# A change to a kernel

A Trainium2 kernel in raw Bass for eight cores. Each change is traced through the code before it is run; then its result is given, and at the end why.

## The inputs

From the reference program:

~~~python
kernel_name = 'mk_seq_preln_d1_jaxref_1024_330d30'
def setup_inputs(seed: int = 0):
    np.random.seed(seed)
    _w = jnp.asarray
    def _L0_attn_setup():
        import jax, jax.numpy as jnp
        import numpy as np
        KEY_DIM = 64
        key = jax.random.key(seed)
        ks = jax.random.split(key, 5)
        B, N, D, H, K, V = (2, 2048, 1024, 16, 64, 64)
        scale = 0.02
        return {'x': jax.random.normal(ks[0], (B, N, D), dtype=jnp.float32), 'query_proj': jax.random.normal(ks[1], (H, K, D), dtype=jnp.float32) * scale, 'key_proj': jax.random.normal(ks[2], (D, K), dtype=jnp.float32) * scale, 'value_proj': jax.random.normal(ks[3], (D, V), dtype=jnp.float32) * scale, 'output_proj': jax.random.normal(ks[4], (D, H, V), dtype=jnp.float32) * scale}
    _L0_attn_in = _L0_attn_setup()
    def _L0_ffn_setup():
        import jax, jax.numpy as jnp
        import numpy as np
        D_MODEL = 1024
        M = 64
        INNER = 16
        key = jax.random.key(seed)
        ks = jax.random.split(key, 9)
        def init(k, shape, fan_in):
            bound = 1.0 / np.sqrt(fan_in)
            return jax.random.uniform(k, shape, jnp.float32, -bound, bound)
        x = jax.random.normal(ks[0], (16, 4096, D_MODEL), dtype=jnp.float32)
        Win = init(ks[1], (D_MODEL, M), D_MODEL)
        bin_ = init(ks[2], (M,), D_MODEL)
        W1 = init(ks[3], (M, INNER), 1)
        b1 = init(ks[4], (M, INNER), 1)
        W2 = init(ks[5], (M, INNER), INNER)
        b2 = init(ks[6], (M,), INNER)
        Wout = init(ks[7], (M, D_MODEL), M)
        bout = init(ks[8], (D_MODEL,), M)
        return {'x': x, 'Win': Win, 'bin_': bin_, 'W1': W1, 'b1': b1, 'W2': W2, 'b2': b2, 'Wout': Wout, 'bout': bout}
    _L0_ffn_in = _L0_ffn_setup()
    _d = {
        "L0_attn_x": _L0_attn_in["x"],
        "L0_attn_query_proj": _L0_attn_in["query_proj"],
        "L0_attn_key_proj": _L0_attn_in["key_proj"],
        "L0_attn_value_proj": _L0_attn_in["value_proj"],
        "L0_attn_output_proj": _L0_attn_in["output_proj"],
        "L0_ffn_Win": _L0_ffn_in["Win"],
        "L0_ffn_bin_": _L0_ffn_in["bin_"],
        "L0_ffn_W1": _L0_ffn_in["W1"],
        "L0_ffn_b1": _L0_ffn_in["b1"],
        "L0_ffn_W2": _L0_ffn_in["W2"],
        "L0_ffn_b2": _L0_ffn_in["b2"],
        "L0_ffn_Wout": _L0_ffn_in["Wout"],
        "L0_ffn_bout": _L0_ffn_in["bout"],
    }
    _x0 = _d["L0_attn_x"]
    _d["L0_attn_x"] = jax.random.normal(jax.random.fold_in(jax.random.key(seed), 1), (4, 4096, 1024), dtype=_x0.dtype)
    del _x0
    return _d
~~~

## The kernel

This version passes the check below. Parts that the changes do not touch are left out, as marked.

~~~python
import contextlib
import numpy as np
import ml_dtypes
import concourse.bass as bass
import concourse.mybir as mybir
from concourse.bass_utils import run_bass_kernel_spmd
from concourse.alu_op_type import AluOpType as ALU
F32 = mybir.dt.float32
BF16 = mybir.dt.bfloat16
AF = mybir.ActivationFunctionType
D = 1024
DCH = 8
NOWN = 2048
NFULL = 4096
NHP = 8
NK = 4
NTW = 512
NTILES = 32
NSLAB = 8
OTILES = 16
EPS = 1e-5
NPT = 8
SEGS = [(0, hp, 4 * sl, 4 * sl + 4) for sl in range(2) for hp in range(4)]
SEGS += [(0, hp, 0, 8) for hp in range(4, NHP)]
SEGS += [(0, hp, 4 * sl, 4 * sl + 4) for sl in range(2, NSLAB) for hp in range(NHP)]
SEGS += [(k, hp, 0, 32) for k in range(1, NK) for hp in range(NHP)]
SEG_AT = [0]
for _k, _hp, _a, _b in SEGS:
    SEG_AT.append(SEG_AT[-1] + _b - _a)
NG = SEG_AT[-1]
SEG_OF = [s for s in range(len(SEGS)) for _ in range(SEG_AT[s + 1] - SEG_AT[s])]
LAST = NK - 1
GROUPS = [[4 * b + t for t in range(4)] for b in range(LAST)] + [[12, 13], [14, 15]]
GROUP_OF = {t: gi for gi, ts in enumerate(GROUPS) for t in ts}
def last_part(s):
    return SEGS[s][3] == 32
def queries_of(s):
    k, i, a, b = SEGS[s]
    return [("Q", k, c) for c in ([i] if k < LAST else [2 * (i % 4), 2 * (i % 4) + 1])]
def pv_at(s, r):
    d = 1 if SEGS[s][0] == 0 else 2
    if r < d:
        return []
    if r < 3 * d:
        return list(range(3 * (r - d), 3 * (r - d) + 3))
    return [2 * r, 2 * r + 1]
def phase_a_order():
    def q(k, *chunks):
        return [("Q", k, c) for c in chunks]
    o = [("V", 0, 0)] + q(0, 1, 2, 3) + [("K", 1, 0), ("V", 1, 0)] + q(0, 4, 5, 6, 7)
    for s in range(2, NSLAB):
        o += [("K", s, 0), ("V", s, 0)]
    return o + q(1, *range(NHP))
def output_parts(b):
    op = [[("op", 4 * b + t, h) for h in range(2)] for t in range(4)]
    fo = [("fo", 4 * b + t, h) for t in range(4) for h in range(2)]
    return op + [[], [("s2", b, 0)], fo[0:4], fo[4:8]]
# ... lines 58 to 74 left out
USES = phase_a_order() + later_order()
USE_NO = {u: n for n, u in enumerate(USES)}
def slab_buf(s):
    return s if s < 4 else 4 if s % 2 == 0 else 0
def heads_moved(n):
    k = 8 * LAST
    return 16 * (n // 2 + 1) if n < k else 16 * (k // 2) + 32 * ((n - k) // 2 + 1)
AHEAD = [4, 4, 4, 3, 2, 0]
AHEAD_1 = [4, 4, 2, 1, 0, 0]
class Dry:
    def wait_ge(self, *a, **k):
        return self
    then_inc = matmul = transpose = tensor_copy = tensor_scalar = tensor_tensor = wait_ge
    scalar_tensor_tensor = bn_stats = bn_aggr = wait_ge
SLOT = 92
SCORES = 22
SWITCH = 20
HALF = 12
PIECE = 22
PE_LAG = 25
DVE_LAG = 40
TR_LAG = 6
def pace(pe_side, dve_side):
# ... lines 98 to 100 left out
    def note(name, value, later=0):
        at[name, value] = now[0] + later
        if name in ("trd", "otd"):
            moves.append((name, value - 1))
    def ok(need, lag):
        return all(v <= 0 or at.get((name, v), 1 << 30) <= now[0] - lag for name, v in need)
# ... lines 107 to 109 left out
    def run(which, gen, where):
        counts[where][now[0]] = counts[where].get(now[0], 0) + 1
        head[which] = next(gen, None)
    def force(want, where):
        n = 0
        while not ok(want, -TR_LAG):
            mm = [("smd", v) for name, v in want if name == "sev"]
            if not ok(mm, 0) and ok(head["pe"], -TR_LAG):
                run("pe", pe, "pe" + where)
                n += 1
            else:
                assert head["dve"] is not None and ok(head["dve"][0], -TR_LAG), (now, head)
                run("dve", dve, "dve" + where)
        return n
    pe_lag = dve_lag = 0
    for g in range(-2, NG + 1):
        now[0] = g
        forced = 0
        if g + 2 < NG:
            s = SEG_OF[g + 2]
            mc = SEGS[s][2] + g + 2 - SEG_AT[s]
            want = [("sev", USE_NO.get(q, -1) + 1) for q in queries_of(s)]
            want.append(("sev", USE_NO.get(("K", mc // 4, 0), -1) + 1))
            if g == -2:
                want.append(("sev", USE_NO["V", 0, 0] + 1))
# ... lines 135 to 141 left out
        if g < 0 or g >= NG:
            continue
        s = SEG_OF[g]
        halves = pv_at(s, g - SEG_AT[s])
        forced += force([("sev", USE_NO["V", (SEGS[s][2] + h // 2) // 4, 0] + 1) for h in halves], "_v")
        pe_lag = min(pe_lag + PIECE * forced, PE_LAG)
        t = SCORES + HALF * len(halves) + (SWITCH if halves or forced else 0)
        switch = 0 if halves or forced else SWITCH
        while head["pe"] is not None and ok(head["pe"], 1):
            if pe_lag + t + switch + PIECE - SLOT > PE_LAG:
                break
            run("pe", pe, "pe")
            t += switch + PIECE
            switch = 0
        pe_lag = max(0, pe_lag + t - SLOT)
        room = SLOT + (0 if g + 1 in SEG_AT else DVE_LAG)
        while head["dve"] is not None and ok(head["dve"][0], 1) and dve_lag + head["dve"][1] <= room:
            dve_lag += head["dve"][1]
            run("dve", dve, "dve")
        dve_lag = max(0, dve_lag - SLOT)
    return counts, moves
def build_nc():
    nc = bass.Bass("TRN2", target_bir_lowering=False)
    x_own = nc.dram_tensor("x_own", [NOWN, D], F32, kind="ExternalInput").ap()
    x_oth = nc.dram_tensor("x_oth", [NOWN, D], F32, kind="ExternalInput").ap()
    wq_d = nc.dram_tensor("wq", [NHP, 128, DCH * 128], F32, kind="ExternalInput").ap()
    wk_d = nc.dram_tensor("wk", [128, DCH * 64], F32, kind="ExternalInput").ap()
    wv_d = nc.dram_tensor("wv", [128, DCH * 64], F32, kind="ExternalInput").ap()
    wp_d = nc.dram_tensor("wp", [128, DCH * D], F32, kind="ExternalInput").ap()
    win_d = nc.dram_tensor("win2", [128, DCH * 128], F32, kind="ExternalInput").ap()
    wout_d = nc.dram_tensor("wout2", [128, D], F32, kind="ExternalInput").ap()
    w1p_d = nc.dram_tensor("w1p", [128, 8], F32, kind="ExternalInput").ap()
    b1p_d = nc.dram_tensor("b1p", [128, 8], F32, kind="ExternalInput").ap()
    w2p_d = nc.dram_tensor("w2p", [128, 8], F32, kind="ExternalInput").ap()
    bin2_d = nc.dram_tensor("bin2", [128, 1], F32, kind="ExternalInput").ap()
    b2h_d = nc.dram_tensor("b2h", [128, 1], F32, kind="ExternalInput").ap()
    bout_d = nc.dram_tensor("boutbc", [128, D], F32, kind="ExternalInput").ap()
    ident_d = nc.dram_tensor("ident", [128, 128], BF16, kind="ExternalInput").ap()
    out_d = nc.dram_tensor("out", [NOWN, D], F32, kind="ExternalOutput").ap()
    xo_r = x_own.rearrange("(t p) d -> t p d", p=128)
    xt_r = x_oth.rearrange("(t p) d -> t p d", p=128)
    out_r = out_d.rearrange("(t p) d -> t p d", p=128)
    def xtile(i):
        return xo_r[i] if i < OTILES else xt_r[i - OTILES]
    st = contextlib.ExitStack()
    with st:
        def sbuf(name, shape, dt):
            return st.enter_context(nc.sbuf_tensor(name, shape, dt))
        def psum(name, shape):
            return st.enter_context(nc.psum_tensor(name, shape, F32))
        def sem(name):
            return st.enter_context(nc.semaphore("sem_" + name))
        wqb = sbuf("wqb", [128, NHP, DCH, 128], BF16)
        xtra = sbuf("xtra", [128, 4, D], F32)
        wpb = xtra[:, :, :].rearrange("p t d -> p (t d)").bitcast(BF16).rearrange("p (c d) -> p c d", d=D)
        wkb = sbuf("wkb", [128, DCH, 128], BF16)
        wvb = sbuf("wvb", [128, DCH, 64], BF16)
        winb = sbuf("winb", [128, DCH, 128], BF16)
        woutb = sbuf("woutb", [128, D], BF16)
        identb = sbuf("identb", [128, 128], BF16)
        boutbc = sbuf("boutbc_s", [128, D], F32)
        ones1 = sbuf("ones1", [1, 128], F32)
        w1p = sbuf("w1p_s", [128, 8], F32)
        b1p = sbuf("b1p_s", [128, 8], F32)
        b1adj = sbuf("b1adj", [128, 8], F32)
        w2p = sbuf("w2p_s", [128, 8], F32)
        bin2 = sbuf("bin2_s", [128, 1], F32)
        b2h = sbuf("b2h_s", [128, 1], F32)
        mhalf = sbuf("mhalf", [128, 1], F32)
        lnst = sbuf("lnst", [128, 4, 12], F32)
        lnmv = sbuf("lnmv", [128, 4, 2], F32)
        lnve = sbuf("lnve", [128, 4, 1], F32)
        rstd = sbuf("rstd", [128, 4, 1], F32)
        k2t = sbuf("k2t", [128, NFULL], BF16)
        vab = sbuf("vab", [128, 32, 65], BF16)
        r1t = sbuf("r1t", [128, 5, DCH, NTW], BF16)
        qt = sbuf("qt", [128, 2, NHP, NTW], BF16)
        ot = sbuf("ot", [128, 2, NHP, NTW], BF16)
        ptu = sbuf("ptu", [128, NPT, 1024], BF16)
        xbuf = sbuf("xbuf", [128, 4, D], F32)
        r1u = sbuf("r1u", [128, 4, D], BF16)
        oacc = sbuf("oacc", [128, NHP, 2, 260], F32)
        zrec = sbuf("zrec", [128, 2, 2, 4, 1], F32)
# ... lines 225 to 231 left out
        warm = sbuf("warm", [128, 1], F32)
        r2t = r1t[:, 4]
        sps = [psum("spa", [128, 1024]), psum("spb", [128, 1024])]
        obk = psum("ob", [128, 1024])
# ... lines 236 to 238 left out
        small = sem("small_loads")
        xl = [sem(f"xload{q}") for q in range(4)]
        xol = [sem(f"xload_pool{q}") for q in range(4)]
        xtl = [sem(f"xtra_load{q}") for q in range(4)]
        wkl, wvl, wpl, winl, woutl = (sem(n + "_load") for n in ("wk", "wv", "wp", "win", "wout"))
        wql = [sem(f"wq_load{c}") for c in range(NHP)]
        boutl = sem("bout_load")
# ... lines 246 to 248 left out
        veps = sem("var_eps")
        rsd = sem("rstd_set")
        bad = sem("bout_added")
        b1s = sem("b1adj_set")
        bns = sem("bn_stats")
        agg = sem("ln_aggr")
        nrm = sem("normed")
        sev = sem("side_evac")
        oev = sem("o_evac")
# ... lines 258 to 277 left out
        wkd = sem("wk_doubled")
        ptr = sem("first_transposed")
        pta = sem("first_transposes_moved_act")
        ptv = sem("first_transposes_moved_dve")
        kmm = sem("first_k_mm")
        kev = sem("first_k_evac")
        qmm = sem("first_q_mm")
        qev = sem("first_q_evac")
        pvd = sem("pv_mm")
        trl = [sem(f"tile_transposed{q}") for q in range(4)]
        otl = [sem(f"heads_transposed{q}") for q in range(2)]
        def wait_x(e, li):
            if 4 <= li < 8:
                e.wait_ge(xtl[li - 4], 16)
            elif li >= NTILES + 4:
                e.wait_ge(xol[li % 4], 16 * ((li - NTILES) // 4))
            else:
                e.wait_ge(xl[li % 4], 16 * (li // 4 + (li < 4)))
        def xt(li):
            return xtra[:, li - 4, :] if 4 <= li < 8 else xbuf[:, li % 4, :]
        def wait_ev(e, n):
            if n >= 0:
                e.wait_ge(sev, n + 1)
        kbank = [sps[1][:, 512:640], obk[:, 0:128]]
        qbank = [obk[:, 512 + 128 * i:640 + 128 * i] for i in range(3)] + [sps[1][:, 0:128]]
        def pe_side(te, note):
            for n, (kind, a, b) in enumerate(USES):
                bank = side[n % 2]
                free = ("sev", n - 1)
                if kind == "K":
                    yield [free, ("trd", 4 * a + 4)]
                    wait_ev(te, n - 2)
                    for q in range(4):
                        te.wait_ge(trl[q], 16 * a)
                    for j in range(DCH):
                        if j:
                            yield []
                        r = te.matmul(bank[:], wkb[:, j, :], r1t[:, slab_buf(a), j, :],
                                      start=(j == 0), stop=(j == DCH - 1))
                elif kind == "V":
                    yield [free]
                    if a == 0:
                        te.wait_ge(wvl, 16)
                    wait_ev(te, n - 2)
                    for sl in range(4):
                        if sl:
                            yield []
                        for j in range(DCH):
                            r = te.matmul(bank[:, sl * 64:(sl + 1) * 64],
                                          r1t[:, slab_buf(a), j, sl * 128:(sl + 1) * 128],
                                          wvb[:, j, :], start=(j == 0), stop=(j == DCH - 1))
                elif kind == "Q":
                    yield [free, ("onr", 8 * (a - 2) + b + 1 if a >= 2 else 0)]
                    if a == 0:
                        te.wait_ge(wql[b], 16)
                    wait_ev(te, n - 2)
                    for j in range(DCH):
                        if j:
                            yield []
                        r = te.matmul(bank[:], wqb[:, b, j, :], r1t[:, a, j, :],
                                      start=(j == 0), stop=(j == DCH - 1))
                elif kind == "ot":
                    yield [free, ("onr", 8 * a + b + 1)]
                    wait_ev(te, n - 2)
                    te.wait_ge(onr, 8 * a + b + 1)
                    view = bank[:, :].bitcast(BF16)
                    for c in range(4):
                        r = te.transpose(view[:, c * 128:(c + 1) * 128], on[:, b % 2, c, :], identb[:])
                elif kind in ("op", "oq"):
                    blk, t = a // 4, a % 4
                    heads = NHP if kind == "op" else NHP - 2
                    done = 8 * blk + ({12: 3, 14: 6}[a // 2 * 2] if blk == LAST else NHP - 1)
                    yield [free, ("otd", done + 1)]
                    if a == 0 and b == 0:
                        te.wait_ge(wpl, 16)
                    wait_ev(te, n - 2)
                    te.wait_ge(otl[done % 2], heads_moved(done))
                    te.wait_ge(otl[1 - done % 2], heads_moved(done - 1))
                    for c in range(heads):
                        if c:
                            yield []
                        r = te.matmul(bank[:], ot[:, blk % 2, c, t * 128:(t + 1) * 128],
                                      wpb[:, c, b * 512:(b + 1) * 512],
                                      start=(c == 0), stop=(c == heads - 1))
                elif kind == "s2":
                    li = NTILES + GROUPS[a][-1]
                    yield [free, ("trd", li + 1)]
                    if a == 0:
                        te.wait_ge(winl, 16)
                    wait_ev(te, n - 2)
                    for t in GROUPS[a]:
                        te.wait_ge(trl[t % 4], 16 * ((NTILES + t) // 4))
                    for j in range(DCH):
                        if j:
                            yield []
                        w = 128 * len(GROUPS[a])
                        r = te.matmul(bank[:, 0:w], winb[:, j, :], r2t[:, j, 0:w],
                                      start=(j == 0), stop=(j == DCH - 1))
                else:
                    gi, t = GROUP_OF[a], a % 4
                    yield [free, ("g2c", gi + 1)]
                    if a == 0 and b == 0:
                        te.wait_ge(woutl, 16)
                    wait_ev(te, n - 2)
                    te.wait_ge(g2c, gi + 1)
                    r = te.matmul(bank[:], g2b[:, t * 128:(t + 1) * 128],
                                  woutb[:, b * 512:(b + 1) * 512], start=True, stop=True)
                r.then_inc(smd, 1)
                note("smd", n + 1)
        def pv_half(te, s, h):
            k, hp, a, b = SEGS[s]
            n = SEG_AT[s + 1] - SEG_AT[s]
            i, hd = h // 2, h % 2
            g = SEG_AT[s] + i
            for c in range(4):
                r = te.matmul(osum[:, hd, c * 65:(c + 1) * 65],
                              ptu[:, g % NPT, hd * 512 + c * 128:hd * 512 + (c + 1) * 128],
                              vab[:, a + i, :], start=(i == 0 and c == 0), stop=(i == n - 1),
                              skip_group_check=True)
            if h == 2 * n - 1:
                r.then_inc(pvd, 1)
        def ln_stats_a(v, li):
            q = li % 4
            wait_x(v, li)
            v.bn_stats(lnst[:, q, 0:6], xt(li)[:, 0:512])
        def ln_stats_b(v, li):
            q = li % 4
            v.bn_stats(lnst[:, q, 6:12], xt(li)[:, 512:1024]).then_inc(bns, 1)
            v.wait_ge(bns, li + 1)
            v.bn_aggr(lnmv[:, q, :], lnst[:, q, :]).then_inc(agg, 1)
        def ln_stats(v, li):
            ln_stats_a(v, li)
            ln_stats_b(v, li)
        def ln_norm(v, li):
            q = li % 4
            v.wait_ge(rsd, li + 1)
            if 4 <= li < 8:
                v.wait_ge(ptr, li - 3)
            elif li >= 8:
                v.wait_ge(trl[q], 16 * (li // 4 - 1))
            v.tensor_scalar(r1u[:, q, :], xt(li), lnmv[:, q, 0:1], rstd[:, q, :],
                            op0=ALU.subtract, op1=ALU.mult).then_inc(nrm, 1)
        def dve_side(v, note):
            stats = norms = 4
            late = []
            for n, (kind, a, b) in enumerate(USES):
                ahead = [4 * u[1] + (AHEAD[d] if u[1] > 1 else AHEAD_1[d])
                         for d, u in enumerate(USES[n:n + 6]) if u[0] == "K"]
                while ahead and norms < max(ahead):
                    if stats <= min(norms + 1, NTILES - 1):
                        yield [], 70
                        ln_stats_a(v, stats)
                        yield [], 90
                        ln_stats_b(v, stats)
                        stats += 1
                        note("agg", stats)
                    else:
                        yield [("agg", norms + 1)], 82
                        ln_norm(v, norms)
                        norms += 1
                        note("trd", norms, TR_LAG)
                bank = side[n % 2]
                yield [("smd", n + 1)], 42 if kind in ("V", "ot") else 70
                v.wait_ge(smd, n + 1)
                if kind == "K":
                    v.tensor_copy(k2t[:, a * 512:(a + 1) * 512], bank[:]).then_inc(sev, 1)
                elif kind == "V":
                    v.tensor_copy(vab[:, 4 * a:4 * a + 4, 0:64],
                                  bank[:, 0:256].rearrange("p (m d) -> p m d", d=64)).then_inc(sev, 1)
                elif kind == "Q":
                    v.tensor_copy(qt[:, a % 2, b, :], bank[:]).then_inc(sev, 1)
                elif kind == "ot":
                    i, q0 = b % 4, 256 * (b // 4)
                    v.tensor_copy(ot[:, a % 2, 2 * i:2 * i + 2, q0:q0 + 256],
                                  bank[:, :].bitcast(BF16)[:, 0:512].rearrange("p (c t) -> p c t", c=2)
                                  ).then_inc(sev, 1)
                elif kind in ("op", "oq"):
                    t = a % 4
                    if b == 0:
                        wait_x(v, NTILES + a)
                    xh = xbuf[:, t, b * 512:(b + 1) * 512]
                    v.tensor_tensor(xh, xh, bank[:], op=ALU.add).then_inc(sev, 1)
                elif kind == "s2":
                    w = 128 * len(GROUPS[a])
                    v.tensor_copy(s2sb[:, 0:w], bank[:, 0:w]).then_inc(sev, 1)
                else:
                    t = a % 4
                    xh = xbuf[:, t, b * 512:(b + 1) * 512]
                    v.tensor_tensor(xh, xh, bank[:], op=ALU.add).then_inc(sev, 1)
                    note("sev", n + 1)
                    yield [], 70
                    v.wait_ge(sev, n + 1)
                    if a == 0 and b == 0:
                        v.wait_ge(boutl, 16)
                    v.tensor_tensor(xh, xh, boutbc[:, b * 512:(b + 1) * 512], op=ALU.add).then_inc(bad, 1)
# ... lines 473 to 492 left out
                if kind == "s2":
                    f = 16 * a
                    v.wait_ge(sev, n + 1)
                    for p in range(8):
# ... lines 497 to 499 left out
                        v.tensor_scalar(z, s2sb[:, 0:w], w1p[:, p:p + 1], b1adj[:, p:p + 1],
                                        op0=ALU.mult, op1=ALU.add).then_inc(ffn, 1)
                        yield [], 60
                        v.wait_ge(ffn, f + 2 * p + 1)
                        v.tensor_scalar(hh, z, 0.0, w2p[:, p:p + 1], op0=ALU.max,
                                        op1=ALU.mult).then_inc(ffn, 1)
                        if p:
                            yield [], 75
# ... lines 508 to 519 left out
        def run(gen, n):
            for _ in range(n):
                next(gen, None)
        block = st.enter_context(nc.Block())
        @block.tensor
        def _(te):
# ... lines 526 to 528 left out
            for step in range(5):
                if step < 4:
                    te.wait_ge(nrm, step + 1)
                    if step >= 2:
                        te.wait_ge(pta, step - 1)
                    view = side[step % 2][:, :].bitcast(BF16)
                    for j in range(DCH):
                        r = te.transpose(view[:, j * 128:(j + 1) * 128],
                                         r1u[:, step, j * 128:(j + 1) * 128], identb[:])
                    r.then_inc(ptr, 1)
                i = step - 1
                if i < 0:
# ... lines 541 to 560 left out
            for g in range(-2, NG):
# ... lines 562 to 565 left out
                if g + 2 < NG:
# ... lines 567 to 569 left out
                    if r == 0 and s > 0:
                        wait_ev(te, max(USE_NO.get(q, -1) for q in queries_of(s)))
                    if s == 0:
                        te.wait_ge(kev, min(r + 2, 4))
                    elif k == 0 and hp == 0 and (a + r) % 4 == 0:
                        wait_ev(te, USE_NO["K", (a + r) // 4, 0])
# ... lines 576 to 588 left out
                else:
                    te.wait_ge(ex, g + 1)
                run(gen, counts["pe_v"].get(g, 0))
                if g >= 0:
                    s = SEG_OF[g]
                    k, hp, a, b = SEGS[s]
                    for h in pv_at(s, g - SEG_AT[s]):
                        if h == 0 and s > 0:
                            before = SEGS[s - 1]
                            if before[0] == 0:
                                te.wait_ge(oev, s)
                            else:
                                te.wait_ge(onr, 8 * before[0] + before[1] + 1)
                        if k == 0 and hp == 0 and h % 8 == 0:
                            wait_ev(te, USE_NO["V", (a + h // 2) // 4, 0])
                        pv_half(te, s, h)
                run(gen, counts["pe"].get(g, 0))
            run(gen, 1 << 20)
            wait_ev(te, USE_NO["ot", LAST, NHP - 1])
            for t in GROUPS[-1]:
                for h in range(2):
                    for c in (NHP - 2, NHP - 1):
                        r = te.matmul(sps[t % 2][:, h * 512:(h + 1) * 512],
                                      ot[:, LAST % 2, c, t % 4 * 128:(t % 4 + 1) * 128],
                                      wpb[:, c, h * 512:(h + 1) * 512], start=(c == NHP - 2),
                                      stop=(c == NHP - 1))
                r.then_inc(opt, 1)
            for n, t in enumerate(GROUPS[-1]):
                te.wait_ge(xad, n + 1)
                for h in range(2):
                    te.matmul(sps[t % 2][:, h * 512:(h + 1) * 512], ones1[:],
                              boutbc[0:1, h * 512:(h + 1) * 512], start=True, stop=False)
                te.wait_ge(nrm, NTILES + t + 1)
                view = side[n][:, :].bitcast(BF16)
                for j in range(DCH):
                    r = te.transpose(view[:, j * 128:(j + 1) * 128], r1u[:, t % 4, j * 128:(j + 1) * 128],
                                     identb[:])
                r.then_inc(rtt, 1)
            te.wait_ge(rta, 1)
            te.wait_ge(rtv, 1)
            for j in range(DCH):
                r = te.matmul(obk[:, 0:256], winb[:, j, :], r2t[:, j, 256:512],
                              start=(j == 0), stop=(j == DCH - 1))
            r.then_inc(s2t, 1)
            te.wait_ge(g2c, len(GROUPS))
# ... lines 634 to 638 left out
        def o_out(v, s):
# ... lines 640 to 646 left out
            if last_part(s):
# ... lines 648 to 656 left out
                r = v.tensor_tensor(on[:, n % 2].rearrange("p c (h e) -> p h c e", h=2),
                                    src[:, :, :, 0:64], zrec[:, n % 2].to_broadcast([128, 2, 4, 64]),
                                    op=ALU.mult)
                r.then_inc(onr, 1)
        @block.vector
        def _(v):
            ln_stats(v, 0)
            ln_stats(v, 1)
            ln_norm(v, 0)
            ln_norm(v, 1)
            ln_stats(v, 2)
            ln_norm(v, 2)
            ln_stats(v, 3)
            ln_norm(v, 3)
            v.wait_ge(ptr, 4)
            v.tensor_copy(r1t[:, 0, :, 384:512],
                          side[1][:, :].bitcast(BF16).rearrange("p (j t) -> p j t", t=128)).then_inc(ptv, 1)
            v.wait_ge(qmm, 1)
            v.tensor_copy(qt[:, 0, 0, 0:384], obk[:, 512:896]).then_inc(qev, 1)
            v.wait_ge(qmm, 2)
            v.tensor_copy(qt[:, 0, 0, 384:512], qbank[3]).then_inc(qev, 1)
            gen = dve_side(v, lambda *a: None)
            next(gen)
            for g in range(-2, NG + 1):
                run(gen, counts["dve_s"].get(g, 0))
                if g > 0 and g in SEG_AT:
                    o_out(v, SEG_AT.index(g) - 1)
                if g == SEG_AT[32]:
                    v.wait_ge(small, 16 * 5)
                    v.scalar_tensor_tensor(b1adj[:], w1p[:], bin2[:], b1p[:], op0=ALU.mult, op1=ALU.add)
                run(gen, counts["dve_v"].get(g, 0))
                run(gen, counts["dve"].get(g, 0))
            run(gen, 1 << 20)
            for n, t in enumerate(GROUPS[-1]):
                li = NTILES + t
                v.wait_ge(opt, n + 1)
                v.tensor_tensor(xbuf[:, t % 4, :], xbuf[:, t % 4, :], sps[t % 2][:], op=ALU.add).then_inc(xad, 1)
                v.wait_ge(xad, n + 1)
                ln_stats(v, li)
                ln_norm(v, li)
            v.wait_ge(rtt, 2)
            v.tensor_copy(r2t[:, :, 384:512], side[1][:, :].bitcast(BF16).rearrange("p (j t) -> p j t", t=128)
                          ).then_inc(rtv, 1)
            for p in range(8):
                v.wait_ge(rel, p + 1)
                dst = g2b[:, 256:512] if p == 7 else gacc[p % 2][:, 0:256]
                if p == 0:
                    v.tensor_scalar(dst, zt[p % 4], w2p[:, p:p + 1], b2h[:], op0=ALU.mult,
                                    op1=ALU.add).then_inc(gtl, 1)
                else:
                    v.wait_ge(gtl, p)
                    v.scalar_tensor_tensor(dst, zt[p % 4], w2p[:, p:p + 1], gacc[(p + 1) % 2][:, 0:256],
                                           op0=ALU.mult, op1=ALU.add).then_inc(g2c if p == 7 else gtl, 1)
            for t in GROUPS[-1]:
                for h in range(2):
                    v.wait_ge(fot, 2 * (t - GROUPS[-1][0]) + h + 1)
                    xh = xbuf[:, t % 4, h * 512:(h + 1) * 512]
                    v.tensor_tensor(xh, xh, sps[t % 2][:, h * 512:(h + 1) * 512], op=ALU.add).then_inc(oad, 1)
        @block.scalar
        def _(sc):
            sc.wait_ge(wset, 1)
            sc.activation(warm[:], warm[:], AF.Exp)
            sc.wait_ge(wkl, 16)
            sc.activation(wkb[:, :, 64:128], wkb[:, :, 0:64], AF.Copy).then_inc(wkd, 1)
            for step in range(5):
                if step < 3:
                    sc.wait_ge(ptr, step + 1)
                    sc.activation(r1t[:, 0, :, step * 128:(step + 1) * 128],
                                  side[step % 2][:, :].bitcast(BF16).rearrange("p (j t) -> p j t", t=128),
                                  AF.Copy).then_inc(pta, 1)
                i = step - 1
                if i >= 0:
                    sc.wait_ge(kmm, i + 1)
                    sc.activation(k2t[:, i * 128:(i + 1) * 128], kbank[i % 2], AF.Copy).then_inc(kev, 1)
            for g in range(NG):
                sc.wait_ge(smm, g + 1)
                sc.activation(ptu[:, g % NPT, :], sps[g % 2][:], AF.Exp, scale=0.125).then_inc(ex, 1)
            sc.wait_ge(rtt, 1)
            sc.activation(r2t[:, :, 256:384], side[0][:, :].bitcast(BF16).rearrange("p (j t) -> p j t", t=128),
                          AF.Copy).then_inc(rta, 1)
            sc.wait_ge(s2t, 1)
            for p in range(8):
                if p >= 4:
                    sc.wait_ge(gtl, p - 3)
                sc.activation(zt[p % 4], obk[:, 0:256], AF.Relu, bias=b1adj[:, p:p + 1],
                              scale=w1p[:, p:p + 1]).then_inc(rel, 1)
            for n, t in enumerate(GROUPS[-1]):
                sc.wait_ge(oad, 2 * n + 2)
                sc.dma_start(out_r[t][:, 512:1024], xbuf[:, t % 4, 512:1024]).then_inc(osa, 16)
            sc.wait_ge(osa, 32)
        def rstd_of(e, li):
            q = li % 4
            e.wait_ge(agg, li + 1)
            e.tensor_scalar(lnve[:, q, :], lnmv[:, q, 1:2], EPS, None, op0=ALU.add).then_inc(veps, 1)
            e.wait_ge(veps, li + 1)
            e.tensor_tensor(rstd[:, q, :], lnve[:, q, :], mhalf[:], op=ALU.pow).then_inc(rsd, 1)
        @block.gpsimd
        def _(e):
            e.dma_start(wkb[:, :, 0:64], wk_d.rearrange("p (j m) -> p j m", m=64)).then_inc(wkl, 16)
            e.dma_start(wqb[:, 0], wq_d[0].rearrange("p (j m) -> p j m", m=128)).then_inc(wql[0], 16)
            e.memset(warm[:], 0.0).then_inc(wset, 1)
            e.memset(mhalf[:], -0.5)
            e.memset(ones1[:], 1.0)
            e.memset(vab[:, :, 64:65], 1.0).then_inc(pset, 1)
            e.wait_ge(pset, 1)
            for i in range(NTILES):
                rstd_of(e, i)
                if i == 2:
                    e.dma_start(wvb[:], wv_d.rearrange("p (j m) -> p j m", m=64)).then_inc(wvl, 16)
                for c in {2: [1], 3: [2, 3], 5: [4], 6: [5], 7: [6], 8: [7]}.get(i, []):
                    e.dma_start(wqb[:, c], wq_d[c].rearrange("p (j m) -> p j m", m=128)).then_inc(wql[c], 16)
                if i == 20:
                    e.dma_start(winb[:], win_d.rearrange("p (j m) -> p j m", m=128)).then_inc(winl, 16)
                    e.dma_start(woutb[:], wout_d).then_inc(woutl, 16)
                    e.wait_ge(nrm, 8)
                    e.dma_start(wpb, wp_d.rearrange("p (c d) -> p c d", d=D)).then_inc(wpl, 16)
            for ts in GROUPS[:-1]:
                for t in ts:
                    rstd_of(e, NTILES + t)
                for t in ts:
                    e.wait_ge(bad, 2 * t + 2)
                    e.dma_start(out_r[t], xbuf[:, t % 4, :]).then_inc(ost[t % 4], 16)
                for t in ts:
                    if t + 4 < OTILES:
                        e.wait_ge(ost[t % 4], 16 * (t // 4 + 1))
                        e.dma_start(xbuf[:, t % 4, :], xo_r[t + 4]).then_inc(xol[t % 4], 16)
            for t in GROUPS[-1]:
                rstd_of(e, NTILES + t)
            for q in range(4):
                e.wait_ge(ost[q], 16 * (NK if q < 2 else NK - 1))
        def tile_transpose(e, li, dst):
            e.wait_ge(nrm, li + 1)
            e.dma_start_transpose(dst, r1u[:, li % 4, :]).then_inc(trl[li % 4], 16)
        def head_transpose(e, k, i):
            n = 8 * k + i
            if i == 0 and k >= 2:
                wait_ev(e, USE_NO["op", 4 * (k - 2) + 3, 1])
            e.wait_ge(onr, n + 1)
            if k < LAST:
                e.dma_start_transpose(ot[:, k % 2, i, :].rearrange("p (c t) -> p c t", c=4),
                                      on[:, n % 2].rearrange("p c t -> p (c t)")).then_inc(otl[n % 2], 16)
            else:
                q0 = 256 * (i // 4)
                for c in range(2):
                    e.dma_start_transpose(
                        ot[:, k % 2, 2 * (i % 4) + c, q0:q0 + 256].rearrange("p (c t) -> p c t", c=2),
                        on[:, n % 2, 2 * c:2 * c + 2].rearrange("p c t -> p (c t)")).then_inc(otl[n % 2], 16)
        @block.sync
        def _(e):
            e.dma_start(identb[:], ident_d).then_inc(idl, 16)
            for i in range(4):
                e.dma_start(xbuf[:, i, :], xtile(i)).then_inc(xl[i], 16)
            for i in range(4, 8):
                wait_x(e, i - 2)
                e.dma_start(xt(i), xtile(i)).then_inc(xtl[i - 4], 16)
            for i in range(8, 12):
                e.wait_ge(nrm, i - 7)
                e.dma_start(xt(i), xtile(i)).then_inc(xl[i % 4], 16)
            for kind, n in moves:
                if kind == "otd":
                    if n < 8 * NK - 1:
                        head_transpose(e, n // 8, n % 8)
                    continue
                if n >= NTILES:
                    t = n - NTILES
                    if t == GROUPS[GROUP_OF[t]][0]:
                        wait_ev(e, USE_NO["s2", GROUP_OF[t] - 1, 0] if t else USE_NO["V", 6, 0])
                    tile_transpose(e, n, r2t[:, :, t % 4 * 128:t % 4 * 128 + 128])
                    continue
                sl = n // 4
                if n >= 8:
                    e.wait_ge(nrm, n + 1)
                    src = xtile(n + 4) if n < NTILES - 4 else xo_r[n % 4]
                    e.dma_start(xbuf[:, n % 4, :], src).then_inc(xl[n % 4], 16)
                if sl in (5, 6, 7) and n % 4 == 0:
                    last = [i for i, u in enumerate(USES) if u[:2] == ("V", sl - 2) or sl == 5 and u[:2] == ("Q", 0)]
                    wait_ev(e, max(last))
                tile_transpose(e, n, r1t[:, slab_buf(sl), :, n % 4 * 128:n % 4 * 128 + 128])
                if n == 10:
                    e.dma_start(w1p[:], w1p_d).then_inc(small, 16)
                    e.dma_start(b1p[:], b1p_d).then_inc(small, 16)
                    e.dma_start(w2p[:], w2p_d).then_inc(small, 16)
                    e.dma_start(bin2[:], bin2_d).then_inc(small, 16)
                    e.dma_start(b2h[:], b2h_d).then_inc(small, 16)
                if n == 20:
                    e.dma_start(boutbc[:], bout_d).then_inc(boutl, 16)
            for n, t in enumerate(GROUPS[-1]):
                e.wait_ge(oad, 2 * n + 1)
                e.dma_start(out_r[t][:, 0:512], xbuf[:, t % 4, 0:512]).then_inc(osp, 16)
            e.wait_ge(osp, 32)
    return nc
_NC_CACHE = {}
def _get_nc():
    if "nc" not in _NC_CACHE:
        _NC_CACHE["nc"] = build_nc()
    return _NC_CACHE["nc"]
def host_prep(inputs):
# ... lines 854 to 867 left out
    def chunks(w):
        return np.ascontiguousarray(w.reshape(DCH, 128, -1).transpose(1, 0, 2).reshape(128, -1))
    wq = Wq.transpose(2, 0, 1).reshape(DCH, 128, NHP, 128)
    common = {
        "wq": np.ascontiguousarray(wq.transpose(2, 1, 0, 3).reshape(NHP, 128, D)),
# ... lines 873 to 893 left out
def kernel(**inputs):
    in_maps = host_prep(inputs)
    nc = _get_nc()
    res = run_bass_kernel_spmd(nc, in_maps, core_ids=list(range(8)))
    out = np.empty((4, 4096, 1024), np.float32)
    for c in range(8):
        b, h = c // 2, c % 2
        out[b, h * NOWN:(h + 1) * NOWN] = np.asarray(res.results[c]["out"])
    return out
~~~

## The check

Each version is built for the chip and then run in the instruction-level simulator with its race detector on. The run must end, and the outputs must be finite and agree with the reference within bounds. A version can fail by a data race, a semaphore race, a deadlock, NaN or inf, wrong values, a read of memory that it has not written, or a refusal by the build. The simulator fills memory that was never written with NaN and refuses most reads of bytes that still belong to an earlier tile.

## Change 1, to the kernel above

~~~diff
--- before.py
+++ after.py
@@ -20,6 +20,7 @@
 OTILES = 16
 EPS = 1e-5
 NPT = 8
+ON_ACT = (5, 7)
 SEGS = [(0, hp, 4 * sl, 4 * sl + 4) for sl in range(2) for hp in range(4)]
 SEGS += [(0, hp, 0, 8) for hp in range(4, NHP)]
 SEGS += [(0, hp, 4 * sl, 4 * sl + 4) for sl in range(2, NSLAB) for hp in range(NHP)]
@@ -208,6 +209,7 @@
         bin2 = sbuf("bin2_s", [128, 1], F32)
         b2h = sbuf("b2h_s", [128, 1], F32)
         mhalf = sbuf("mhalf", [128, 1], F32)
+        nbias = sbuf("nbias", [128, 4, 1], F32)
         lnst = sbuf("lnst", [128, 4, 12], F32)
         lnmv = sbuf("lnmv", [128, 4, 2], F32)
         lnve = sbuf("lnve", [128, 4, 1], F32)
@@ -284,6 +286,8 @@
         qmm = sem("first_q_mm")
         qev = sem("first_q_evac")
         pvd = sem("pv_mm")
+        nbs = sem("neg_mean_set")
+        nra = sem("normed_by_act")
         trl = [sem(f"tile_transposed{q}") for q in range(4)]
         otl = [sem(f"heads_transposed{q}") for q in range(2)]
         def wait_x(e, li):
@@ -295,6 +299,11 @@
                 e.wait_ge(xl[li % 4], 16 * (li // 4 + (li < 4)))
         def xt(li):
             return xtra[:, li - 4, :] if 4 <= li < 8 else xbuf[:, li % 4, :]
+        def wait_normed(e, li):
+            if li in ON_ACT:
+                e.wait_ge(nra, ON_ACT.index(li) + 1)
+            else:
+                e.wait_ge(nrm, li + 1 - sum(i < li for i in ON_ACT))
         def wait_ev(e, n):
             if n >= 0:
                 e.wait_ge(sev, n + 1)
@@ -305,15 +314,18 @@
                 bank = side[n % 2]
                 free = ("sev", n - 1)
                 if kind == "K":
-                    yield [free, ("trd", 4 * a + 4)]
+                    parts = [(0, 3), (3, 4)] if a == 1 else [(0, 4)]
+                    yield [free, ("trd", 4 * a + parts[0][1])]
                     wait_ev(te, n - 2)
-                    for q in range(4):
-                        te.wait_ge(trl[q], 16 * a)
-                    for j in range(DCH):
-                        if j:
-                            yield []
-                        r = te.matmul(bank[:], wkb[:, j, :], r1t[:, slab_buf(a), j, :],
-                                      start=(j == 0), stop=(j == DCH - 1))
+                    for t0, t1 in parts:
+                        for q in range(t0, t1):
+                            te.wait_ge(trl[q], 16 * a)
+                        cols = slice(128 * t0, 128 * t1)
+                        for j in range(DCH):
+                            if j % (4 if t1 - t0 == 1 else 1) == 0 and t0 + j:
+                                yield [("trd", 4 * a + t1)] if j == 0 else []
+                            r = te.matmul(bank[:, cols], wkb[:, j, :], r1t[:, slab_buf(a), j, cols],
+                                          start=(j == 0), stop=(j == DCH - 1))
                 elif kind == "V":
                     yield [free]
                     if a == 0:
@@ -349,7 +361,7 @@
                     done = 8 * blk + ({12: 3, 14: 6}[a // 2 * 2] if blk == LAST else NHP - 1)
                     yield [free, ("otd", done + 1)]
                     if a == 0 and b == 0:
-                        te.wait_ge(wpl, 16)
+                        te.wait_ge(wpl, 16 * DCH)
                     wait_ev(te, n - 2)
                     te.wait_ge(otl[done % 2], heads_moved(done))
                     te.wait_ge(otl[1 - done % 2], heads_moved(done - 1))
@@ -424,7 +436,7 @@
                 ahead = [4 * u[1] + (AHEAD[d] if u[1] > 1 else AHEAD_1[d])
                          for d, u in enumerate(USES[n:n + 6]) if u[0] == "K"]
                 while ahead and norms < max(ahead):
-                    if stats <= min(norms + 1, NTILES - 1):
+                    if stats <= min(norms + 1, max(ahead) - 1):
                         yield [], 70
                         ln_stats_a(v, stats)
                         yield [], 90
@@ -432,8 +444,9 @@
                         stats += 1
                         note("agg", stats)
                     else:
-                        yield [("agg", norms + 1)], 82
-                        ln_norm(v, norms)
+                        if norms not in ON_ACT:
+                            yield [("agg", norms + 1)], 82
+                            ln_norm(v, norms)
                         norms += 1
                         note("trd", norms, TR_LAG)
                 bank = side[n % 2]
@@ -729,6 +742,13 @@
                     sc.wait_ge(kmm, i + 1)
                     sc.activation(k2t[:, i * 128:(i + 1) * 128], kbank[i % 2], AF.Copy).then_inc(kev, 1)
             for g in range(NG):
+                if g in (6, 11):
+                    i = (6, 11).index(g)
+                    li = ON_ACT[i]
+                    sc.wait_ge(nbs, i + 1)
+                    sc.wait_ge(ptr, li - 3)
+                    sc.activation(r1u[:, li % 4, :], xt(li), AF.Identity, bias=nbias[:, li % 4, :],
+                                  scale=rstd[:, li % 4, :]).then_inc(nra, 1)
                 sc.wait_ge(smm, g + 1)
                 sc.activation(ptu[:, g % NPT, :], sps[g % 2][:], AF.Exp, scale=0.125).then_inc(ex, 1)
             sc.wait_ge(rtt, 1)
@@ -750,6 +770,10 @@
             e.tensor_scalar(lnve[:, q, :], lnmv[:, q, 1:2], EPS, None, op0=ALU.add).then_inc(veps, 1)
             e.wait_ge(veps, li + 1)
             e.tensor_tensor(rstd[:, q, :], lnve[:, q, :], mhalf[:], op=ALU.pow).then_inc(rsd, 1)
+            if li in ON_ACT:
+                e.wait_ge(rsd, li + 1)
+                e.tensor_scalar(nbias[:, q, :], lnmv[:, q, 0:1], rstd[:, q, :], -1.0, op0=ALU.mult,
+                                op1=ALU.mult).then_inc(nbs, 1)
         @block.gpsimd
         def _(e):
             e.dma_start(wkb[:, :, 0:64], wk_d.rearrange("p (j m) -> p j m", m=64)).then_inc(wkl, 16)
@@ -763,13 +787,17 @@
                 rstd_of(e, i)
                 if i == 2:
                     e.dma_start(wvb[:], wv_d.rearrange("p (j m) -> p j m", m=64)).then_inc(wvl, 16)
-                for c in {2: [1], 3: [2, 3], 5: [4], 6: [5], 7: [6], 8: [7]}.get(i, []):
+                for c in {2: [1], 3: [2], 4: [3], 8: [4], 9: [5], 10: [6], 11: [7]}.get(i, []):
                     e.dma_start(wqb[:, c], wq_d[c].rearrange("p (j m) -> p j m", m=128)).then_inc(wql[c], 16)
                 if i == 20:
                     e.dma_start(winb[:], win_d.rearrange("p (j m) -> p j m", m=128)).then_inc(winl, 16)
                     e.dma_start(woutb[:], wout_d).then_inc(woutl, 16)
-                    e.wait_ge(nrm, 8)
-                    e.dma_start(wpb, wp_d.rearrange("p (c d) -> p c d", d=D)).then_inc(wpl, 16)
+                if i >= 24:
+                    c = i - 24
+                    if c == 0:
+                        e.wait_ge(nra, 2)
+                    wait_normed(e, 6)
+                    e.dma_start(wpb[:, c, :], wp_d[:, c * D:(c + 1) * D]).then_inc(wpl, 16)
             for ts in GROUPS[:-1]:
                 for t in ts:
                     rstd_of(e, NTILES + t)
@@ -785,7 +813,7 @@
             for q in range(4):
                 e.wait_ge(ost[q], 16 * (NK if q < 2 else NK - 1))
         def tile_transpose(e, li, dst):
-            e.wait_ge(nrm, li + 1)
+            wait_normed(e, li)
             e.dma_start_transpose(dst, r1u[:, li % 4, :]).then_inc(trl[li % 4], 16)
         def head_transpose(e, k, i):
             n = 8 * k + i
@@ -809,9 +837,6 @@
             for i in range(4, 8):
                 wait_x(e, i - 2)
                 e.dma_start(xt(i), xtile(i)).then_inc(xtl[i - 4], 16)
-            for i in range(8, 12):
-                e.wait_ge(nrm, i - 7)
-                e.dma_start(xt(i), xtile(i)).then_inc(xl[i % 4], 16)
             for kind, n in moves:
                 if kind == "otd":
                     if n < 8 * NK - 1:
@@ -825,13 +850,15 @@
                     continue
                 sl = n // 4
                 if n >= 8:
-                    e.wait_ge(nrm, n + 1)
+                    wait_normed(e, n)
                     src = xtile(n + 4) if n < NTILES - 4 else xo_r[n % 4]
                     e.dma_start(xbuf[:, n % 4, :], src).then_inc(xl[n % 4], 16)
                 if sl in (5, 6, 7) and n % 4 == 0:
                     last = [i for i, u in enumerate(USES) if u[:2] == ("V", sl - 2) or sl == 5 and u[:2] == ("Q", 0)]
                     wait_ev(e, max(last))
                 tile_transpose(e, n, r1t[:, slab_buf(sl), :, n % 4 * 128:n % 4 * 128 + 128])
+                if n < 8:
+                    e.dma_start(xt(n + 4), xtile(n + 4)).then_inc(xl[n % 4], 16)
                 if n == 10:
                     e.dma_start(w1p[:], w1p_d).then_inc(small, 16)
                     e.dma_start(b1p[:], b1p_d).then_inc(small, 16)
~~~

### Trace

1. The diff, hunk by hunk.
   - `ON_ACT = (5, 7)`: constant.
   - `nbias`: new SBUF tensor, [128, 4, 1] F32, 16 bytes per partition.
   - `nbs`, `nra`: new semaphores.
   - `wait_normed`: maps a tile to an `nra` or a lowered `nrm` value.
   - K in `pe_side`: slab 1 split into columns 0:384 and 384:512.
   - `wpl`: wait becomes 16 * DCH = 128.
   - `dve_side`: stats capped at `max(ahead) - 1`; `ln_norm` skipped for tiles 5 and 7.
   - Scalar loop: at g = 6 and 11 an Identity activation writes `r1u`.
   - `rstd_of`: `nbias` for tiles 5 and 7.
   - gpsimd loop: weight loads moved; `wpb` in eight parts at i = 24 to 31.
   - `tile_transpose` and the n >= 8 branch on sync: `wait_normed`.
   - sync: the loop loading tiles 8 to 11 goes, with its `nrm >= i - 7` waits; those loads now follow `tile_transpose` for n = 4 to 7.

2. Does ACT have its operands? Tile 5 is written as `r1u[:, 1, :]` from `xtra[:, 1, :]`, with bias `nbias[:, 1, :]` and scale `rstd[:, 1, :]`. `sc.wait_ge(nbs, i + 1)` follows GpSimd's `e.wait_ge(rsd, li + 1)`, which follows `agg`, which follows `wait_x` for tile 5 on DVE. So the load, mean and rstd are all ordered before the activation. Identity gives rstd * x - mean * rstd, the same normalisation. Per-partition scale and bias pointers are legal for an ACTIVATE, as the Trainium skill states on its ScalarE page.

3. May ACT overwrite `r1u` slots 1 and 3? Their earlier contents are tiles 1 and 3, read by the PE transposes. `sc.wait_ge(ptr, li - 3)` gives 2 and 4, which are those transposes. Closed there.

4. Is the later reuse of the statistics ordered, now that DVE no longer reads them itself? Tile 9's `bn_aggr` overwrites `lnmv[:, 1]`, and DVE's `bn_stats` for 9 first waits `xl[1] >= 32`. That load is issued on sync after `tile_transpose(5)`, whose `wait_normed` asks `nra >= 1`; ACT increments it after waiting on `nbs`. So GpSimd's read of `lnmv` and ACT's read of `rstd` precede tile 9's writes. Slot 3 goes the same way with `nra >= 2`. The moved load closes this.

5. Do the moved loads still respect the readers of `xbuf`? Before tile 8's load, sync has waited `nrm >= 5` for tile 4. DVE issues the norms 0, 1, 2, 3, 4 in order, so all four slots have been read. `xl[0]` then reaches 32, which is what `wait_x(8)` asks.

6. The values of `nrm` by hand. DVE norms run 0, 1, 2, 3, 4, 6, 8, 9 and so on. `wait_normed(4)` asks 5; tile 6 asks 7 - 1 = 6; tile 8 asks 9 - 2 = 7; tile 31 asks 30; tile 32 asks 31; tile 45 asks 44. Each matches the running count. `tile_transpose` is right for every tile.

7. `wpb` overlays `xtra`. At c = 0 GpSimd waits `nra >= 2` (tiles 5, 7) and `nrm >= 6` (tiles 4, 6). Later parts follow in GpSimd's order, so every reader of `xtra` is done. The eight DMAs add 128, and `te.wait_ge(wpl, 16 * DCH)` takes only the full total.

8. Could ACT's new waits stall the early pipeline? USES starts V0, Q1, Q2, Q3, K1. At n = 2, `ahead` is 4 + 2 = 6, so stats 5 comes before Q2's evacuation, which `force` wants by PE step g = 6 (segment 2 starts at 8). At n = 3, `ahead` is 8, so stats 7 comes before Q3's evacuation, wanted by g = 10. ACT needs them at g = 6 and 11, and DVE's `o_out` calls before those places concern segments already exponentiated. That looks satisfiable. The exact placement of K1 on PE depends on left-out lines of `pace`, so nothing is concluded from it.

9. K1 in parts: each column range gets its own `start` and `stop`. The first range spans columns 0:384 and ends its chain before 384:512 begins. A `first_mm` clears bits over the whole bank, not data, so the finished columns survive.

10. Remaining users of `nrm`. The PE opening waits `nrm` 1 to 4 for tiles 0 to 3, below the skipped tiles, so it is unaffected. The PE tail has
   `te.wait_ge(nrm, NTILES + t + 1)`
   for `GROUPS[-1]` = [14, 15], and no hunk alters it. It asks 32 + 14 + 1 = 47, then 48.

11. How far does `nrm` rise now? The only printed increment is in `ln_norm`. Before the change: tiles 0 to 3 directly, 4 to 31 in `dve_side` (`ahead` for K7 ends at 28 + 4 = 32), tiles 32 to 45 for the earlier groups, then 46 and 47 in the tail: 48 in all, agreeing with the old waits up to 48. Some of the calls for 32 to 45 lie in left-out lines of `dve_side`, but the unshifted waits of the old code fix one increment per tile. Now tiles 5 and 7 increment `nra` instead. After tile 46, `nrm` is 45; after tile 47, it is 46.

12. Can anything else bring it to 47? On DVE the tail runs `ln_norm` for 46 and 47 and then `v.wait_ge(rtt, 2)`. `rtt` is incremented by PE only after the wait for 47. ACT waits `rtt >= 1` as well. DVE has no further norm. PE therefore stands at 47 with the semaphore at 46, DVE and ACT stand on `rtt`, sync waits on `oad`, which DVE has not reached. The cycle never opens.

13. Does something fail before that? The data orders checked in steps 3 to 7 close, and the new operands are in SBUF with legal forms: GpSimd's `tensor_scalar` on `nbias` touches no PSUM. The tail wait is unmet on every schedule, since the total is a fixed count. An earlier stall around the ACT waits is only possible, and would be the same kind. The forecast is that the kernel runs through nearly all its work and then hangs in the tail at the unadjusted PE wait for 47.

Verdict before the run: it deadlocks (chance of passing: 3 in 100).

### Result

The version deadlocked.

~~~text
DeadlockException: Deadlock detected!
simulate(): machine quiescent with 5 timeline(s) still parked — deadlock:
  Core 0: PE is stuck at I-12748 (EventSemaphore, just before kernel.py:637): sem_normed (Sem140) is 46 and must be >= 47. Everything found on this core that adds to it has run; DVE I-13940 (TensorScalarPtr, kernel.py:430) is the last in program order.
  Core 0: PL is stuck at I-16610 (EventSemaphore): barrier_Pool_Activation_PE_DVE_SP_gather (Sem96) is 0 and must be >= 4. ACT I-16601 (Drain, just after kernel.py:765) would add 1, but comes 21 instructions after I-16048, where ACT is stuck; 3 more instructions would add to it.
  Core 0: ACT is stuck at I-16048 (EventSemaphore, just before kernel.py:755): sem_tail_transposed (Sem150) is 0 and must be >= 1. PE I-12756 (Matmult, kernel.py:637) would add 1, but comes 8 instructions after I-12748, where PE is stuck; 1 more instruction would add to it.
  Core 0: DVE is stuck at I-13941 (EventSemaphore, just before kernel.py:711): sem_tail_transposed (Sem150) is 0 and must be >= 2. PE I-12756 (Matmult, kernel.py:637) would add 1, but comes 8 instructions after I-12748, where PE is stuck; 1 more instruction would add to it.
  Core 0: SP is stuck at I-16591 (EventSemaphore, just before kernel.py:872): sem_tail_out_added (Sem157) is 0 and must be >= 1. DVE I-13967 (TensorTensor, kernel.py:727) would add 1, but comes 26 instructions after I-13941, where DVE is stuck; 3 more instructions would add to it.
~~~

## Trying a fix

Steps 10 to 12 found it: PE's `sem_normed` is 46 and must be >= 47, at the unchanged `te.wait_ge(nrm, NTILES + t + 1)`. A repair must lower that wait by the two `ON_ACT` tiles, as `wait_normed` does; no other printed wait needs shifting.

~~~diff
--- before.py
+++ after.py
@@ -632,5 +632,5 @@
                     te.matmul(sps[t % 2][:, h * 512:(h + 1) * 512], ones1[:],
                               boutbc[0:1, h * 512:(h + 1) * 512], start=True, stop=False)
-                te.wait_ge(nrm, NTILES + t + 1)
+                wait_normed(te, NTILES + t)
                 view = side[n][:, :].bitcast(BF16)
                 for j in range(DCH):
~~~

For tiles 46 and 47 PE now asks 45 and 46, exactly the counts reached after each tile's norm, so `r1u` is still complete before its transposes and `rtt` can rise. No semaphore or memory is added. The remaining risk is a fault in the short tail that the stop hid, or wrong values from the ACT norm; the orders in steps 3 to 7 and 9 argue against it. Chance of passing: 90 in 100.

The patched version passed the check.

The run confirms the cure: PE's tail waits end and the outputs agree with the reference; the patched version was not run on a chip. Each lowered wait still follows its own tile's norm, so the fault is mended rather than hidden. No order beyond the old is added, and nothing of the change or its overlap is given up. The other printed waits on `nrm` need no mending. The rest of the tail, which the deadlock had hidden, passed too.

## Why change 1 failed

A wait for at least a count never ends when the count lies above everything that the program can add to the semaphore. The rule comes from the code and the message. Before the change every tile incremented `nrm`, 48 in all, so the unshifted index matched its own tile. A chip would hang too (not run): the Trainium skill's page on debugging hangs lists unsatisfiable semaphore waits as a cause.

The trace in hindsight. The forecast was right. Steps 10 to 12 decided the case and they hold; step 12 leaves out Pool, which the message shows parked at a barrier. Step 11 leaned on left-out lines of `dve_side` for the calls of tiles 32 to 45; the printed count confirms its total. Step 8 left K1's placement open because of `pace`; the failing run reached the tail and the patched version passed, so the ACT waits caused no earlier stall.

To carry over. When a change moves some increments of a counting semaphore to another semaphore, recount its total and check every remaining wait on it, including unrolled tails that no hunk touches.
